# A change to a kernel

A Trainium2 kernel in Tile. Each change is traced through the code before it is run; then its result is given, and at the end why.

## The kernel

This version passes the check below. Parts that the changes do not touch are left out, as marked.

~~~python
# ... lines 1 to 13 stand in the diff
PSUM = bass.MemoryType.PSUM
BEHIND = mybir.DependencyInfo(mybir.DependencyClass.NoSync, mybir.DependencyReason.DATA)
AFTER = mybir.DependencyInfo(mybir.DependencyClass.Sync, mybir.DependencyReason.DATA)
P = 128
H = 16
DH = 8
SLOT = 32
MX = 2 * DH
BG = 4
AG = 2
# ... lines 24 to 37 stand in the diff
    tc: tile.TileContext,
    x: bass.AP,
    ctx_1024: bass.AP,
    g_xattn: bass.AP,
    g_ffn: bass.AP,
    Wqkv: bass.AP,
    bqkv: bass.AP,
    Wqkv_aux: bass.AP,
    bqkv_aux: bass.AP,
    Wo: bass.AP,
    bo: bass.AP,
    g_head: bass.AP,
    gate_w: bass.AP,
    gate_bias: bass.AP,
    We_gate: bass.AP,
    We_up: bass.AP,
    We_down: bass.AP,
    Ws_gate: bass.AP,
    Ws_up: bass.AP,
    Ws_down: bass.AP,
    out: bass.AP,
):
    nc = tc.nc
    B, S, D = x.shape
    NBLK = B // BG
    TB = BG * S
    const = ctx.enter_context(tc.tile_pool(name="const", bufs=1))
    keep = ctx.enter_context(tc.tile_pool(name="keep", bufs=1))
    dram = ctx.enter_context(tc.tile_pool(name="dram", bufs=1, space=bass.MemoryType.DRAM))
    ictx = ExitStack()
    lp = ctx.enter_context(tc.tile_pool(name="lp", bufs=2))
    fix = ctx.enter_context(tc.tile_pool(name="fix", bufs=1))
    work = ctx.enter_context(tc.tile_pool(name="work", bufs=2))
    ps_s = ctx.enter_context(tc.tile_pool(name="ps_s", bufs=3, space=PSUM))
    early = ExitStack()
    ps_m = [early.enter_context(tc.tile_pool(name="ps_m", bufs=2, space=PSUM))]
    ps_y = []
    def bank(name):
        return ps_m[-1].tile([P, 512], F32, tag="m", name=name)
    def banks(name):
        return ps_s.tile([P, 2, 512], F32, tag="s", name=name)
    def share_banks():
        early.close()
        ps_m.append(ctx.enter_context(tc.tile_pool(name="ps_m1", bufs=1, space=PSUM)))
        ps_y.append(ctx.enter_context(tc.tile_pool(name="ps_y", bufs=1, space=PSUM)))
    x_sb = [keep.tile([P, BG, D], F32, name=f"x{bg}") for bg in range(NBLK)]
    ctx_sb_of = {}
    def load_x(a):
        bg, h = divmod(a, BG // AG)
        nc.sync.dma_start(
            out=x_sb[bg][:, ts(h, AG), :],
            in_=x[a * AG : (a + 1) * AG].rearrange("b t d -> t b d"),
        )
    def load_context(a):
        if a * AG < B:
            ctx_sb_of[a] = keep.tile([P, AG, D], F32, tag="ctx", name=f"ctx{a}", bufs=2)
            nc.sync.dma_start(
                out=ctx_sb_of[a], in_=ctx_1024[a * AG : (a + 1) * AG].rearrange("b t d -> t b d")
            )
    init = ictx.enter_context(tc.tile_pool(name="init", bufs=1))
    def load_rows(src, n, name, pool=const):
        t = pool.tile([P, n], F32, name=name)
        nc.sync.dma_start(out=t, in_=src.partition_broadcast(P))
        return t
# ... lines 102 to 109 stand in the diff
        rows = bias[off : off + D].rearrange("(g r e) -> r g e", r=2, e=MX)
# ... lines 111 to 116 stand in the diff
    make_identity(nc, ident)
    warm = banks("warm")
    for n in range(WARM):
        nc.tensor.matmul(warm[:, n % 2, 0:P], ident, ident, start=True, stop=True)
    wpad = const.tile([P, 3, 2, 4, SLOT], F32, name="wpad")
    nc.gpsimd.memset(wpad, 0.0)
    mhalf = const.tile([P, BG], F32, name="mhalf")
    nc.gpsimd.memset(mhalf, -0.5)
    blk = init.tile([P, H, DH], F32, name="blk")
    nc.gpsimd.memset(blk, 1.0)
    for base, step, mult in ((0, -DH, 1), (DH - 1, DH, -1)):
        cleared = nc.gpsimd.affine_select(
            out=blk,
            in_=blk,
            compare_op=ALU.is_ge,
            fill=0.0,
            base=base,
# ... lines 134 to 140 stand in the diff
    nc.vector.tensor_reduce(
        mask, blk[:, :, 0].rearrange("p (g j) -> p j g", j=4), AX.X, ALU.add
    )
    nc.scalar.activation(init.tile([1, 1], F32, name="table"), one, AF.Tanh)
    V = nc.vector
    newest = {}
    def follow(inst, engine):
        if engine in newest:
            tc.add_manual_dep(inst.ins, newest[engine], BEHIND)
        return inst
    def ln_stats(src, mv):
        st = work.tile([P, V.BN_STATS_DIM], F32, tag="bnst", name="bnst", bufs=4)
        V.bn_stats(st, src)
        V.bn_aggr(mv, st)
    def ln_scales(mv, n, name):
        rs = work.tile([P, n], F32, tag=f"rs{n}", name=f"rs_{name}")
        nc.gpsimd.tensor_scalar(rs, mv[:, :, 1], EPS, None, ALU.add)
        k = nc.gpsimd.tensor_tensor(rs, rs, mhalf[:, 0:n], ALU.pow)
        newest["POOL"] = k.ins.name
        return rs
    def normalize(engine, dst, src, mv, rs, i):
        return engine.tensor_scalar(
            dst, src, mv[:, i, 0:1], rs[:, i : i + 1], ALU.subtract, ALU.mult
        )
    for n, (w, off) in enumerate(((wqkv_sb, 0), (wqkv_sb, D), (wqkva_sb, D))):
# ... lines 166 to 174 left out
    def clear_values(n):
        k = follow(nc.gpsimd.memset(vpads[n], 0.0), "POOL")
        tc.add_manual_dep(k.ins, cleared.ins.name, BEHIND)
# ... lines 178 to 181 left out
    def copy_some():
        for qk, bd in copies:
            for r in range(2):
                for j in range(2):
                    if j == 0 and ps_y:
                        nc.scalar.mul(bd[:, r, j, :], qk[:, r], mask[:, j : j + 1])
                    else:
                        nc.gpsimd.tensor_scalar(
                            bd[:, r, j, :], qk[:, r], mask[:, j : j + 1], None, ALU.mult
                        )
        copies.clear()
    parts = {}
    def prepare(a):
        bg, h = divmod(a, BG // AG)
        xs = x_sb[bg][:, ts(h, AG), :]
        ctx_sb = ctx_sb_of.pop(a)
        mv = work.tile([P, AG, 2], F32, tag="mv", name=f"mv{a}")
        for i in range(AG):
            ln_stats(xs[:, i, :], mv[:, i, :])
        rs = ln_scales(mv, AG, f"a{a}")
        yield
        xn = lp.tile([P, AG, D], F32, tag="xn", name=f"xn{a}")
# ... lines 204 to 210 stand in the diff
                nc.tensor.transpose(tp[:, ts((1 - n) * AG + i, P)], src[:, i, :], ident)
        nc.scalar.copy(srcT.rearrange("p k s -> p (k s)"), tp)
        load_context(a + 1)
        if a + 2 < 2 * NBLK:
            load_x(a + 2)
        yield
        qkk = [lp.tile([P, 2, AG * S], F32, tag=f"qk{n}", name=f"qk{a}_{n}") for n in range(3)]
        bds = [lp.tile([P, 2, 2, AG * S], F32, tag=f"bd{n}", name=f"bd{a}_{n}") for n in range(3)]
        vs = vpads[a % 2]
        for n, kind in ((1, 0), (0, 0), (2, 1)):
            pp = bank(f"pp{a}_{n}").rearrange("p (r s) -> p r s", r=2)
            for r in range(2):
                nc.tensor.matmul(
                    pp[:, r],
                    wpad[:, n, r].rearrange("p g e -> p (g e)"),
                    srcT[:, kind],
# ... lines 227 to 229 left out
            if a == 0 and n == 1:
                for k in range(WARM // 2):
                    nc.tensor.matmul(warm[:, k % 2, 0:P], ident, ident, start=True, stop=True)
# ... lines 233 to 240 left out
            else:
                for r in range(2):
                    k = nc.scalar.activation(
# ... lines 244 to 246 left out
                        scale=mask[:, 0:1],
# ... lines 248 to 263 left out
        for kind in range(2):
# ... lines 265 to 289 left out
    gw_sb = init.tile([E, D], F32, name="gw_sb")
# ... lines 291 to 294 left out
    bps = banks("bps")
    for n in range(3):
        for r in range(2):
            nc.tensor.matmul(
                bps[:, 0, n * 2 + r : n * 2 + r + 1],
                bpad[:, n, r].rearrange("p g e -> p (g e)"),
                one,
                start=True,
                stop=True,
            )
    V.tensor_copy(bcol.rearrange("p n r -> p (n r)"), bps[:, 0, 0:6])
    for j in range(2):
        V.tensor_scalar(bcolj[:, j], bcol, mask[:, j : j + 1], None, ALU.mult)
    next(steps)
    clear_values(0)
    next(steps)
# ... lines 311 to 316 stand in the diff
    follow(nc.scalar.activation(tgf, gf, AF.Tanh), "ACT")
    follow(
        V.tensor_scalar(gcoef[:, 1, :], gcoef[:, 1, :], HALF, HALF, ALU.mult, ALU.add), "DVE"
    )
    V.tensor_scalar(gcoef[:, 0, :], gcoef[:, 1, :], -1.0, 1.0, ALU.mult, ALU.add)
    for kind, w in enumerate((wqkv_sb, wqkva_sb)):
        V.tensor_tensor(
            wv_sb[:, kind].rearrange("p (h e) -> p h e", e=DH),
            w[:, 2 * D : 3 * D].rearrange("p (h e) -> p h e", e=DH),
            gcoef[:, kind, :].unsqueeze(2).to_broadcast([P, H, DH]),
            ALU.mult,
        )
# ... lines 329 to 334 stand in the diff
                nc.gpsimd.tensor_tensor(
                    cv[:, kind, r].rearrange("p g (j e) -> p g j e", e=DH),
                    bias.rearrange("p (g r j e) -> p r g j e", r=2, j=2, e=DH)[:, r],
                    gcoef[:, kind, :]
                    .rearrange("p (g r j) -> p r g j", r=2, j=2)[:, r]
                    .unsqueeze(3)
                    .to_broadcast([P, 4, 2, DH]),
                    ALU.mult,
                )
        cvs = init.tile([P, D], F32, name="cvs")
        nc.gpsimd.tensor_tensor(
# ... lines 346 to 348 left out
            ALU.add,
        )
        cps = bank("cps")
        nc.tensor.transpose(cps[:, 0:D], cvs, ident)
        nc.tensor.transpose(cps[:, D : D + E], gw_sb, ident[:E, :E])
        cvT = init.tile([P, D], F32, name="cvT")
        V.tensor_copy(cvT, cps[:, 0:D])
        V.tensor_copy(gwT, cps[:, D : D + E])
        bops = bank("bops")
# ... lines 358 to 363 stand in the diff
    wd_sb = keep.tile([P, NPAIR, D], F32, name="wd_sb")
    wsg_sb = keep.tile([P, F], F32, name="wsg_sb")
    wsu_sb = keep.tile([P, F], F32, name="wsu_sb")
    wsd_sb = keep.tile([F, D], F32, name="wsd_sb")
    def load_experts(e0):
        e1, p0 = e0 + 8, e0 // 2
        yield nc.sync.dma_start(
            out=wg_sb[:, e0:e1, :], in_=We_gate[e0:e1].rearrange("e d f -> d e f")
        )
        yield nc.sync.dma_start(
            out=wu_sb[:, e0:e1, :], in_=We_up[e0:e1].rearrange("e d f -> d e f")
        )
        yield nc.sync.dma_start(
            out=wd_sb[:, p0 : p0 + 4, :],
            in_=We_down[e0:e1].rearrange("(p e) f d -> (e f) p d", e=2),
        )
    def load_shared():
        yield nc.sync.dma_start(out=wsg_sb, in_=Ws_gate)
        yield nc.sync.dma_start(out=wsu_sb, in_=Ws_up)
# ... lines 383 to 389 stand in the diff
        qkk, vs, bds = parts[a]
        return b, kind, i, qkk[0], qkk[1 + kind], vs[:, kind], bds[0], bds[1 + kind]
    nm_of = {}
# ... lines 393 to 399 stand in the diff
                p0 = g * SLOT
                mm = nc.tensor.matmul(
                    sp[g // 2][:, g % 2, 2 * r : 2 * r + 2, :],
                    q[p0 : p0 + SLOT, r, ts(i, S)],
                    kbd[p0 : p0 + SLOT, r, :, ts(i, S)],
                    start=True,
                    stop=True,
                )
        reached[u] = mm.ins.name
        for gp in range(2):
            V.tensor_reduce(
                nm[:, :, 2 * gp : 2 * gp + 2, MX].rearrange("p b g -> p g b"),
                sp[gp],
                AX.X,
# ... lines 414 to 416 left out
        nm_of[u] = nm
    qa_of = {}
    def queries(u):
        b, kind, i, q, k, v, qbd, kbd = unit_parts(u)
        nm = nm_of.pop(u)
# ... lines 422 to 433 left out
    def softmax(u):
        b, kind, i, q, k, v, qbd, kbd = unit_parts(u)
        qa = qa_of.pop(u)
        st = [banks(f"st{u}_{gp}").rearrange("p g (n s) -> p g n s", s=S) for gp in range(2)]
        for r in range(2):
            for g in range(4):
                p0 = g * SLOT
                nc.tensor.matmul(
                    st[g // 2][:, g % 2, 2 * r : 2 * r + 2, :],
                    k[p0 : p0 + SLOT, r, ts(i, S)],
                    qa[p0 : p0 + SLOT, r],
# ... lines 445 to 448 left out
        for gp in range(2):
            pt = work.tile([P, 2, 4, S], F32, tag="pt", name=f"pt{u}_{gp}", bufs=3)
            nc.scalar.activation(pt, st[gp], AF.Exp, scale=1.0 / math.sqrt(DH))
            p_of[u].append(pt)
    osb_of = {}
    def values(u):
        b, kind, i, q, k, v, qbd, kbd = unit_parts(u)
        pt = p_of.pop(u)
        op = bank(f"op{u}").rearrange("p (n s) -> p n s", s=S)
        for r in range(2):
            for j in range(2):
                for g in range(4):
                    nc.tensor.matmul(
                        op[g * SLOT : (g + 1) * SLOT, r],
                        v[:, i, g, 2 * r + j, :],
                        pt[g // 2][:, g % 2, 2 * r + j, :],
                        start=j == 0,
# ... lines 466 to 472 stand in the diff
        ot = bank(f"ot{b}")
        for n in range(4):
            nc.tensor.transpose(ot[:, ts(n, S)], osb[:, n, :], ident)
# ... lines 476 to 482 stand in the diff
            rd.unsqueeze(3).to_broadcast([P, H, 2, DH]),
            ALU.mult,
        )
        return at.rearrange("p n j e -> p (n j e)")
    def mix(b, af):
        mt = bank(f"mt{b}")
        for kind in range(2):
            nc.tensor.matmul(
                mt[:, 0:S], af[:, ts(kind, D)], ident, start=kind == 0, stop=kind == 1
            )
        msb = work.tile([P, S], F32, tag="msb", name=f"msb{b}")
        nc.scalar.copy(msb, mt[:, 0:S])
        return msb
    def project(b, msb):
        bg, i = divmod(b, BG)
        yp = bank(f"yp{b}")
        nc.tensor.matmul(yp[:, 0:D], msb, wo_sb, start=True, stop=True)
# ... lines 500 to 510 stand in the diff
            if i == 1:
                yield False
        yield True
# ... lines 514 to 520 stand in the diff
        lg = bank(f"lg{t}")
        for i in range(BG):
            nc.tensor.matmul(lg[:, ts(i, E)], xt[:, ts(i, P)], gwT, start=True, stop=True)
        s = new([BG, E], "sc")
# ... lines 525 to 533 stand in the diff
        yield False
        v = sb.rearrange("p t (g m) -> p (t g) m", g=NG)
        G = BG * NG
        hi, lo = new([G, 4], "hi4"), new([G, 4], "lo4")
        V.tensor_tensor(hi, v[:, :, 0:4], v[:, :, 4:8], ALU.max)
        V.tensor_tensor(lo, v[:, :, 0:4], v[:, :, 4:8], ALU.min)
        for m in (2, 1):
            h2, l2, mn = new([G, m], f"hi{m}"), new([G, m], f"lo{m}"), new([G, m], f"mn{m}")
# ... lines 542 to 546 left out
            if m == 2:
                yield False
        gs = new([BG, NG], "gs")
        V.tensor_tensor(gs.rearrange("p t g -> p (t g)"), hi[:, :, 0], lo[:, :, 0], ALU.add)
        yield False
        other = gs.unsqueeze(2).to_broadcast([P, BG, NG, NG])
        own = gs.unsqueeze(3).to_broadcast([P, BG, NG, NG])
        gt, eq = new([BG, NG, NG], "gt"), new([BG, NG, NG], "eq")
        V.tensor_tensor(gt, other, own, ALU.is_gt)
        V.tensor_tensor(eq, other, own, ALU.is_equal)
        yield False
        V.tensor_tensor(eq, eq, lower.unsqueeze(1).to_broadcast([P, BG, NG, NG]), ALU.mult)
        V.tensor_tensor(gt, gt, eq, ALU.add)
        yield False
        gm = new([G], "gm")
        V.tensor_reduce(gm, gt.rearrange("p t i j -> p (t i) j"), AX.X, ALU.add)
        V.tensor_scalar(gm, gm, float(TG), None, ALU.is_lt)
        pen = new([G], "pen")
        V.tensor_scalar(pen, gm, BIG, -BIG, ALU.mult, ALU.add)
        yield False
        V.tensor_tensor(v, v, gm.unsqueeze(2).to_broadcast([P, G, E // NG]), ALU.mult)
        V.tensor_tensor(v, v, pen.unsqueeze(2).to_broadcast([P, G, E // NG]), ALU.add)
        yield False
        sel = new([BG, E], "sel")
        for i in range(BG):
            top = rt.tile([P, TOPK], F32, tag="top", name=f"top{t}_{i}", bufs=4)
            V.max(top, sb[:, i, :])
            V.match_replace(sel[:, i, :], top, sb[:, i, :], -3.3e38)
# ... lines 575 to 581 stand in the diff
        V.tensor_reduce(den, tw, AX.X, ALU.add)
        V.tensor_scalar(den, den, 1e-20, None, ALU.add)
# ... lines 584 to 625 stand in the diff
            sums[t] = ps_y[0].tile([P, TB], F32, tag="y", name=f"y{t}")
        nc.tensor.matmul(
            sums[t],
            wd_sb[:, n, :] if n < NPAIR else wsd_sb,
            h if n < NPAIR else h[0:F],
            start=n == NPAIR,
            stop=n == NPAIR - 1,
        )
        if n == NPAIR - 1:
            ysb = hp.tile([P, TB], F32, tag="th", name=f"ysb{t}", bufs=3)
            w = TB // 2 if t == NBLK - 1 else TB
            for k in range(TB // w):
                nc.scalar.activation(
                    ysb[:, ts(k, w)], sums[t][:, ts(k, w)], AF.Identity, scale=tgf
                )
            ended.append((t, ysb, w // P))
    ended = []
    def finish(t, ysb, w):
        yt = bank(f"yt{t}")
        for k in range(BG // w):
            for i in range(k * w, (k + 1) * w):
                nc.tensor.transpose(yt[:, ts(i, P)], ysb[:, ts(i, P)], ident)
            xs = x_sb[t][:, ts(k, w), :]
            V.tensor_tensor(
                xs.rearrange("p t d -> p (t d)"),
                yt[:, ts(k, w * P)],
                xs.rearrange("p t d -> p (t d)"),
                ALU.add,
            )
# ... lines 655 to 669 stand in the diff
    takes_bank = False
    outputs = iter(())
    def route_some(n, free=False):
        nonlocal routed, takes_bank
        for _ in range(n):
            if not routing or takes_bank and not free:
                return
            free = False
            takes_bank = next(routing[0], None)
            if takes_bank is None:
                routing.pop(0)
                routed += 1
                if routed == 1:
                    share_banks()
    def use_bank():
        if ended:
            finish(*ended.pop(0))
        else:
            route_some(1, True)
    def output(b, osb):
        at = divide(b, osb)
        yield
        msb = mix(b, at)
        yield
        project(b, msb)
        if b % BG == BG - 1:
            routing.append(route(b // BG))
    def more(it):
        next(it, None)
    tc_order = ExitStack()
    tc_order.enter_context(
        tc.manual_schedule(
            engines={
                mybir.EngineType.PE,
                mybir.EngineType.Activation,
                mybir.EngineType.DVE,
                mybir.EngineType.Pool,
# ... lines 707 to 713 stand in the diff
        if u % UA == 0 and 0 < u:
            steps = prepare(u // UA + 1) if u < NU - UA else iter(())
        mixed = bool(ps_y)
        if 0 <= u - 1 < NU:
            queries(u - 1)
        if u == 0:
            first, steps = steps, prepare(1)
            more(steps)
            more(steps)
        if u < NU:
            scores_max(u)
        if u == 0:
            finish_gates()
            more(first)
            ictx.close()
# ... lines 729 to 734 stand in the diff
                in_=lower,
                compare_op=ALU.is_gt,
                fill=0.0,
                base=0,
                pattern=[[1, NG], [-1, NG]],
# ... lines 740 to 747 stand in the diff
            more(steps)
            copy_some()
        osb = values(u - 2) if 0 <= u - 2 < NU else None
        if osb is not None:
            outputs = output((u - 2) // 2, osb)
        if 0 <= u - 1 < NU:
            softmax(u - 1)
        if not mixed:
            more(outputs)
            route_some(1)
            if k == 0 < u:
                more(steps)
            if u:
                more(steps)
            copy_some()
            route_some(2)
            if k % 2 == 0:
                use_bank()
            continue
        add_up()
        if k % 2 == 0:
            more(outputs)
        elif k == 1:
            more(steps)
# ... lines 772 to 778 stand in the diff
        elif k == 2:
            more(steps)
        else:
            use_bank()
# ... lines 783 to 789 stand in the diff
        else:
            more(steps)
# ... lines 792 to 811 stand in the diff
    "x",
    "ctx_1024",
    "g_xattn",
    "g_ffn",
    "L0_xattn_Wqkv",
    "L0_xattn_bqkv",
    "L0_xattn_Wqkv_aux",
# ... lines 819 to 832 left out
def kernel(**inputs):
# ... lines 834 to 840 left out
    for name in _INS:
        a = _np.ascontiguousarray(inputs[name])
        arrays[f"in_{name}_dram"] = a
        args.append(
            nc.dram_tensor(
# ... lines 846 to 848 left out
    for i, (shape, dtype) in enumerate(_OUTS):
        dt = _mybir.dt.from_np(_np.dtype(dtype))
        args.append(nc.dram_tensor(f"out_{i}_dram", shape, dt, kind="ExternalOutput").ap())
# ... lines 852 to 856 left out
~~~

## The check

Each version is built for the chip and then run in the instruction-level simulator with its race detector on. The run must end, and the outputs must be finite and agree with the reference within bounds. A version can fail by a data race, a semaphore race, a deadlock, NaN or inf, wrong values, a read of memory that it has not written, or a refusal by the build. The simulator fills memory that was never written with NaN and refuses most reads of bytes that still belong to an earlier tile. Tile gives a tile its slot at its first write; tiles of one tag take their slots in the order in which the code first writes them, while other ready work may be reordered; a deadlock over slots is found when the kernel is built.

## Change 1, to the kernel above

~~~diff
--- before.py
+++ after.py
@@ -1,13 +1,16 @@
 import math
 from contextlib import ExitStack
 from functools import partial
+from itertools import islice
 import concourse.bass as bass
 import concourse.tile as tile
 from concourse import mybir
-from concourse.bass import ts
+from concourse.bass import IndirectOffsetOnAxis, ds, ts
 from concourse.masks import make_identity
 from concourse._compat import with_exitstack
 F32 = mybir.dt.float32
+I32 = mybir.dt.int32
+U32 = mybir.dt.uint32
 AF = mybir.ActivationFunctionType
 ALU = mybir.AluOpType
 AX = mybir.AxisListType
@@ -24,14 +27,23 @@
 E = 64
 F = 64
 NPAIR = E // 2
-PQ = 2
+PQ = 1
+S0 = 1
+ROUNDS = (3, 3)
+DUE = 46
+MORE = 9
 LAG = 2
 WARM = 16
 NG, TG, TOPK = 8, 4, 8
+EG = E // NG
+GP = EG // 2
+ST = 128
+QS = 4
 ROUTE_SCALE = 2.5
 HALF = 0.5
 BIG = 3.0e38
 EPS = 1e-5
+ROUND = 12582912.0
 @with_exitstack
 def gated_block_kernel(
     ctx: ExitStack,
@@ -102,8 +114,8 @@
     bpad = init.tile([1, 3, 2, 4, SLOT], F32, name="bpad")
     nc.vector.memset(bpad, 0.0)
     nc.vector.memset(bpad[:, 1:3, :, :, MX : MX + 1], 1.0)
-    wqkv_sb = const.tile([P, 3 * D], F32, name="wqkv_sb")
-    wqkva_sb = const.tile([P, 3 * D], F32, name="wqkva_sb")
+    wqkv_sb = init.tile([P, 3 * D], F32, name="wqkv_sb")
+    wqkva_sb = init.tile([P, 3 * D], F32, name="wqkva_sb")
     load_x(0)
     nc.scalar.dma_start(out=wqkv_sb, in_=Wqkv)
     for n, (bias, off) in enumerate(((bqkv, 0), (bqkv, D), (bqkv_aux, D))):
@@ -111,6 +123,22 @@
         nc.sync.dma_start(out=bpad[:, n, :, :, 0:MX], in_=rows.unsqueeze(0))
     nc.scalar.dma_start(out=wqkva_sb, in_=Wqkv_aux)
     load_context(0)
+    NW = D + E
+    NT = [-(-(n * TB * TG // ST + NG - 1) // QS) * QS for n in ROUNDS]
+    NQ = [n // QS for n in NT]
+    xslot = [dram.tile([n * ST, NW], F32, tag=f"xs{c}", name=f"xslot{c}") for c, n in enumerate(NT)]
+    yslot = [dram.tile([n * ST, D], F32, tag=f"ys{c}", name=f"yslot{c}") for c, n in enumerate(NT)]
+    S1 = S0 + sum(ROUNDS)
+    between = keep.tile([1, 1], F32, name="between")
+    zero = keep.tile([P, NW], F32, name="zero")
+    nc.gpsimd.memset(zero, 0.0)
+    def clear_slots():
+        for c, n in enumerate(NT):
+            rows = xslot[c].rearrange("(a p r) d -> a p r d", p=P, r=8)
+            for a in range(n * ST // P // 8):
+                yield nc.sync.dma_start(
+                    out=rows[a], in_=zero.unsqueeze(1).to_broadcast([P, 8, NW])
+                )
     one = init.tile([1, 1], F32, name="one")
     nc.vector.memset(one, 1.0)
     ident = const.tile([P, P], F32, name="ident")
@@ -134,7 +162,7 @@
             pattern=[[step, H], [0, DH]],
             channel_multiplier=mult,
         )
-    nmpads = [fix.tile([P, 4, 4, SLOT], F32, name=f"nm{n}") for n in range(3)]
+    nmpads = [fix.tile([P, 4, 4, SLOT], F32, name=f"nm{n}") for n in range(2)]
     for t in nmpads:
         nc.vector.memset(t, 0.0)
     mask = const.tile([P, 4], F32, name="mask")
@@ -204,7 +232,7 @@
         for i in range(AG):
             normalize(nc.gpsimd if a else V, xn[:, i, :], xs[:, i, :], mv, rs, i)
         yield
-        srcT = lp.tile([P, 2, AG * S], F32, tag="srcT", name=f"srcT{a}")
+        srcT = lp.tile([P, 2, AG * S], F32, tag="srcT", name=f"srcT{a}", bufs=1)
         tp = bank(f"tp{a}")
         for n, src in enumerate((ctx_sb, xn)):
             for i in range(AG):
@@ -311,6 +339,7 @@
     next(steps)
     tgx = const.tile([P, 1], F32, name="tgx")
     tgf = const.tile([P, 1], F32, name="tgf")
+    tgf2 = const.tile([P, 1], F32, name="tgf2")
     gcoef = init.tile([P, 2, H], F32, name="gcoef")
     follow(nc.scalar.activation(gcoef[:, 1, :], gh, AF.Tanh, scale=HALF), "ACT")
     follow(nc.scalar.activation(tgx, gx, AF.Tanh), "ACT")
@@ -329,6 +358,7 @@
     next(steps)
     def finish_gates():
         V.tensor_scalar(wo_sb, wo_sb, tgx, None, ALU.mult)
+        V.tensor_scalar(tgf2, tgf, 2.0, None, ALU.mult)
         cv = init.tile([P, 2, 2, 4, MX], F32, name="cv")
         for kind, bias in enumerate((bv_bc, bva_bc)):
             for r in range(2):
@@ -358,6 +388,40 @@
         nc.tensor.matmul(bops[:, 0:D], cvT, wo_sb, start=True, stop=True)
         V.scalar_tensor_tensor(tgbo, bo_bc, tgx, bops[:, 0:D], ALU.mult, ALU.add)
     gwT = const.tile([P, E], F32, name="gwT")
+    ones = const.tile([P, P], F32, name="ones")
+    before = const.tile([P, P], F32, name="before")
+    number = const.tile([P, NG], F32, name="number")
+    tcol = const.tile([P, 1], F32, name="tcol")
+    def count_tables():
+        nc.gpsimd.memset(ones, 1.0)
+        nc.gpsimd.affine_select(
+            out=before,
+            in_=ones,
+            compare_op=ALU.is_gt,
+            fill=0.0,
+            base=0,
+            pattern=[[1, P]],
+            channel_multiplier=-1,
+        )
+        nc.gpsimd.iota(
+            number, [[1, NG]], base=0, channel_multiplier=0, allow_small_or_imprecise_dtypes=True
+        )
+        nc.gpsimd.iota(
+            tcol, [[P, 1]], base=0, channel_multiplier=1, allow_small_or_imprecise_dtypes=True
+        )
+        for c in range(len(ROUNDS)):
+            for k in state[c]:
+                nc.gpsimd.memset(state[c][k], 0.0)
+    place, table, state = [], [], []
+    for c, n in enumerate(ROUNDS):
+        place.append(keep.tile([P, n * BG, TG], U32, name=f"place{c}"))
+        table.append(keep.tile([1, P], I32, name=f"table{c}"))
+        state.append(
+            {
+                k: keep.tile([P, w], F32, tag=f"st_{k}{c}", name=f"{k}{c}")
+                for k, w in (("cnt", NG), ("tiles", NG), ("off", NG), ("used", 1), ("owner", NG))
+            }
+        )
     lower = const.tile([P, NG, NG], F32, name="lower")
     wg_sb = keep.tile([P, E, F], F32, name="wg_sb")
     wu_sb = keep.tile([P, E, F], F32, name="wu_sb")
@@ -383,7 +447,10 @@
         yield nc.sync.dma_start(out=wsd_sb, in_=Ws_down)
     weight_loads = [partial(load_experts, e0) for e0 in range(0, E, 8)] + [load_shared]
     mv2 = [keep.tile([P, BG, 2], F32, tag=f"mv2_{i}", name=f"mv2_{i}") for i in range(NBLK)]
-    w_dram = [dram.tile([E, TB], F32, tag=f"wd{t}", name=f"w_dram{t}") for t in range(NBLK)]
+    w_dram = {
+        t: dram.tile([E, TB], F32, tag=f"wd{t}", name=f"w_dram{t}")
+        for t in (*range(S0), *range(S1, NBLK))
+    }
     def unit_parts(u):
         b, kind = divmod(u, 2)
         a, i = divmod(b, AG)
@@ -393,7 +460,7 @@
     reached = {}
     def scores_max(u):
         b, kind, i, q, k, v, qbd, kbd = unit_parts(u)
-        nm = nmpads[u % 3]
+        nm = nmpads[u % 2]
         sp = [banks(f"sp{u}_{gp}").rearrange("p g (n s) -> p g n s", s=S) for gp in range(2)]
         for r in range(2):
             for g in range(4):
@@ -466,7 +533,7 @@
                         stop=j == 1,
                     )
         if kind == 0:
-            osb_of[b] = work.tile([P, 4, S], F32, tag="osb", name=f"osb{b}")
+            osb_of[b] = work.tile([P, 4, S], F32, tag="osb", name=f"osb{b}", bufs=1)
         nc.scalar.copy(osb_of[b][:, 2 * kind : 2 * kind + 2, :], op[:, 0:2])
         return osb_of.pop(b) if kind else None
     def divide(b, osb):
@@ -476,7 +543,7 @@
         oh = ot.rearrange("p (n e) -> p n e", e=SLOT)
         rd = work.tile([P, H, 2], F32, tag="rd", name=f"rd{b}")
         V.reciprocal(rd, oh[:, :, MX : MX + 2])
-        at = work.tile([P, H, 2, DH], F32, tag="at", name=f"at{b}")
+        at = work.tile([P, H, 2, DH], F32, tag="at", name=f"at{b}", bufs=1)
         V.tensor_tensor(
             at,
             oh[:, :, 0:MX].rearrange("p n (j e) -> p n j e", e=DH),
@@ -500,11 +567,19 @@
         V.tensor_tensor(x_sb[bg][:, i, :], yp[:, 0:D], x_sb[bg][:, i, :], ALU.add)
         ln_stats(x_sb[bg][:, i, :], mv2[bg][:, i, :])
     xT = {}
+    scatters = [[] for _ in ROUNDS]
+    to_scatter = []
+    def scatter_some(n):
+        for _ in range(min(n, len(to_scatter))):
+            f, *a = to_scatter.pop(0)
+            f(*a)
     def route(t):
         def new(shape, tag):
             return rt.tile([P, *shape], F32, tag=tag, name=f"{tag}_{t}")
         rs = ln_scales(mv2[t], BG, f"r{t}")
-        xn = new([BG, D], "xn2")
+        sparse = S0 <= t < S1
+        row = rt.tile([P, BG, NW], F32, tag="row", name=f"row{t}", bufs=2)
+        xn = row[:, :, 0:D]
         yield False
         for i in range(BG):
             normalize(nc.gpsimd, xn[:, i, :], x_sb[t][:, i, :], mv2[t], rs, i)
@@ -514,7 +589,7 @@
         tp = bank(f"xtp{t}")
         for i in range(BG):
             nc.tensor.transpose(tp[:, ts(i, P)], xn[:, i, :], ident)
-        xt = rt.tile([P, TB], F32, tag="xT", name=f"xT{t}", bufs=2)
+        xt = rt.tile([P, TB], F32, tag="xTs" if sparse else "xT", name=f"xT{t}")
         xT[t] = xt
         nc.scalar.copy(xt, tp)
         yield True
@@ -525,9 +600,19 @@
         sf = s.rearrange("p t e -> p (t e)")
         nc.scalar.activation(sf, lg[:, 0 : BG * E], AF.Exp, scale=-1.0)
         yield False
+        if sparse:
+            h = hidden(t, NPAIR)
+            yield False
         V.tensor_scalar(sf, sf, 1.0, None, ALU.add)
         V.reciprocal(s[:, 0:2], s[:, 0:2])
-        yield False
+        yield sparse
+        if sparse:
+            y = bank(f"sh{t}")
+            for i in range(BG):
+                nc.tensor.matmul(y[:, ts(i, D)], h[0:F, ts(i, P)], wsd_sb, start=True, stop=True)
+            xs = x_sb[t].rearrange("p t d -> p (t d)")
+            V.scalar_tensor_tensor(xs, y, tgf, xs, ALU.mult, ALU.add)
+            yield False
         V.reciprocal(s[:, 2:4], s[:, 2:4])
         sb = new([BG, E], "sb")
         V.tensor_tensor(sb, s, gb_bc.unsqueeze(1).to_broadcast([P, BG, E]), ALU.add)
@@ -575,7 +660,7 @@
             if i % 2:
                 yield False
         V.tensor_tensor(sel, sel, sb, ALU.not_equal)
-        tw = new([BG, E], "tw")
+        tw = row[:, :, D:NW]
         V.tensor_tensor(tw, sel, s, ALU.mult)
         yield False
         den = new([BG], "den")
@@ -584,42 +669,267 @@
         V.reciprocal(den, den)
         yield False
         V.tensor_tensor(tw, tw, den.unsqueeze(2).to_broadcast([P, BG, E]), ALU.mult)
-        V.tensor_scalar(tw, tw, HALF * ROUTE_SCALE, None, ALU.mult)
+        V.tensor_scalar(tw, tw, ROUTE_SCALE * (HALF if t < S1 else 1.0), None, ALU.mult)
+        if sparse:
+            yield from find_places(t, gm, row, new)
+            return
         yield True
         wp = bank(f"wp{t}")
         for i in range(BG):
             nc.tensor.transpose(wp[0:E, ts(i, P)], tw[:, i, :], ident)
-        wT = rt.tile([E, TB], F32, tag="wT", name=f"wT{t}")
-        nc.scalar.copy(wT, wp[0:E, :])
-        nc.sync.dma_start(out=w_dram[t], in_=wT)
-        load_weights(t, 0)
+        wT = rt.tile([P, TB], F32, tag="wT", name=f"wT{t}")
+        nc.scalar.copy(wT[0:E], wp[0:E, :])
+        nc.sync.dma_start(out=w_dram[t], in_=wT[0:E])
+    def find_places(t, gm, row, new):
+        c = 0
+        while t - S0 >= sum(ROUNDS[: c + 1]):
+            c += 1
+        t0 = S0 + sum(ROUNDS[:c])
+        st = state[c]
+        sel = gm.rearrange("p (t g) -> p t g", g=NG)
+        pf = new([BG, NG], "pf")
+        V.tensor_copy(pf[:, 0], sel[:, 0])
+        for i in range(1, BG):
+            V.tensor_tensor(pf[:, i], pf[:, i - 1], sel[:, i], ALU.add)
+        yield True
+        pp = bank(f"pos{t}")[:, 0 : (BG + 1) * NG].rearrange("p (t e) -> p t e", e=NG)
+        nc.tensor.matmul(pp[:, 0:BG], before, sel, start=True, stop=False)
+        nc.tensor.matmul(pp[:, 1:BG], ones, pf[:, 0 : BG - 1], start=False, stop=True)
+        nc.tensor.matmul(pp[:, BG], ones, pf[:, BG - 1], start=True, stop=True)
+        pos = new([BG + 1, NG], "pos")
+        V.tensor_copy(pos, pp)
+        yield False
+        nxt, up, more = new([NG], "nxt"), new([NG], "up"), new([NG], "more")
+        V.tensor_tensor(nxt, pos[:, BG], st["cnt"], ALU.add)
+        V.tensor_scalar(up, nxt, 1.0 / ST, 0.5 - 0.5 / ST, ALU.mult, ALU.add)
+        V.tensor_scalar(up, up, ROUND, None, ALU.add)
+        V.tensor_scalar(up, up, ROUND, None, ALU.subtract)
+        V.tensor_tensor(more, up, st["tiles"], ALU.subtract)
+        end, base = new([NG], "end"), new([NG], "base")
+        V.tensor_tensor_scan(end, ones[:, 0:NG], more, st["used"], ALU.mult, ALU.add)
+        V.tensor_tensor(base, end, more, ALU.subtract)
+        yield False
+        offn, thr, shift, diff = (new([NG], k) for k in ("offn", "thr", "shift", "diff"))
+        V.tensor_tensor(offn, base, st["tiles"], ALU.subtract)
+        V.tensor_scalar(offn, offn, float(ST), None, ALU.mult)
+        V.scalar_tensor_tensor(thr, st["tiles"], float(ST), st["cnt"], ALU.mult, ALU.subtract)
+        V.tensor_tensor(shift, st["cnt"], offn, ALU.add)
+        V.tensor_tensor(diff, st["off"], offn, ALU.subtract)
+        yield False
+        def every(a):
+            return a.unsqueeze(1).to_broadcast([P, BG, NG])
+        key, low = new([BG, NG], "key"), new([BG, NG], "low")
+        V.tensor_tensor(low, pos[:, 0:BG], every(thr), ALU.is_lt)
+        V.tensor_tensor(key, pos[:, 0:BG], every(shift), ALU.add)
+        V.tensor_tensor(low, low, every(diff), ALU.mult)
+        V.tensor_tensor(key, key, low, ALU.add)
+        V.scalar_tensor_tensor(key, key, 1.0, sel, ALU.add, ALU.mult)
+        yield False
+        tops = new([BG, TOPK], "tops")
+        for i in range(BG):
+            V.max(tops[:, i, :], key[:, i, :])
+        i0 = (t - t0) * BG
+        V.tensor_scalar(place[c][:, i0 : i0 + BG, :], tops[:, :, 0:TG], -1.0, None, ALU.add)
+        def scatter(i, r):
+            nc.gpsimd.memset(between, 0.0)
+            k = nc.gpsimd.indirect_dma_start(
+                out=xslot[c],
+                out_offset=IndirectOffsetOnAxis(ap=place[c][:, i0 + i, r : r + 1], axis=0),
+                in_=row[:, i, :],
+                in_offset=None,
+            ).ins
+            tc.declare_no_dep(k, group=f"scatter{c}", reason="a place holds one token")
+            tc.add_to_no_dep_group(f"scatter{c}", k)
+            scatters[c].append(k.name)
+        yield False
+        to_scatter.extend((scatter, i, r) for i in range(BG) for r in range(TG))
+        V.scalar_tensor_tensor(diff, more, 0.0, diff, ALU.is_gt, ALU.mult)
+        V.tensor_tensor(st["off"], st["off"], diff, ALU.subtract)
+        V.tensor_copy(st["cnt"], nxt)
+        V.tensor_copy(st["tiles"], up)
+        V.tensor_copy(st["used"], end[:, NG - 1 : NG])
+        own = st["owner"]
+        V.scalar_tensor_tensor(own, base, tcol, own, ALU.is_le, ALU.add)
+        V.scalar_tensor_tensor(own, end, tcol, own, ALU.is_gt, ALU.add)
+        if t + 1 < t0 + ROUNDS[c]:
+            return
+        owner, oc = new([NG], "ownr"), new([1], "oc")
+        V.scalar_tensor_tensor(owner, own, float(ROUNDS[c]), number, ALU.subtract, ALU.mult)
+        V.tensor_reduce(oc, owner, AX.X, ALU.add)
+        yield True
+        orow = bank(f"orow{c}")
+        nc.tensor.matmul(orow[0:1, 0:P], oc, ident, start=True, stop=True)
+        V.tensor_copy(table[c], orow[0:1, 0:P])
     cws = {}
     def load_weights(t, n):
-        cw = hp.tile([P, PQ, TB], F32, tag="cw", name=f"cw{t}_{n}", bufs=3)
-        rows = w_dram[t].rearrange("(n p e) t -> n e p t", p=PQ, e=2)
+        cw = hp.tile([P, TB], F32, tag="cw", name=f"cw{t}_{n}", bufs=3)
         for e in range(2):
             nc.sync.dma_start(
-                out=cw[e * F : (e + 1) * F], in_=rows[n, e].partition_broadcast(F)
+                out=cw[e * F : (e + 1) * F], in_=w_dram[t][2 * n + e].partition_broadcast(F)
             )
         cws[t, n] = cw
+    def shaped(h, gate):
+        return h if len(gate.shape) == 2 else h.rearrange("p (e f) -> p e f", e=EG)
+    def silu_times(name, m, gu, gate, alone, h):
+        th = hp.tile([P, TB], F32, tag="th", name=f"th{name}", bufs=3)
+        if alone:
+            nc.scalar.activation(th[0:m], gu[0:m, 0], AF.Silu)
+        else:
+            nc.scalar.activation(th[0:m], gu[0:m, 0], AF.Tanh, scale=HALF)
+            V.scalar_tensor_tensor(th[0:m], th[0:m], 1.0, gu[0:m, 0], ALU.add, ALU.mult)
+        V.tensor_tensor(th[0:m], gu[0:m, 1], th[0:m], ALU.mult)
+        if gate is None:
+            nc.gpsimd.tensor_scalar(h[0:m], th[0:m], 1.0 if alone else HALF, None, ALU.mult)
+        elif alone:
+            V.tensor_tensor(shaped(h, gate), shaped(th, gate), gate, ALU.mult)
+        else:
+            nc.gpsimd.tensor_tensor(shaped(h, gate), shaped(th, gate), gate, ALU.mult)
+        return h
     def hidden(t, n):
         m = P if n < NPAIR else F
-        if n % PQ == 0 and n < NPAIR and (n // PQ + 1) * PQ < NPAIR:
-            load_weights(t, n // PQ + 1)
+        if n == NPAIR and not S0 <= t < S1:
+            for k in range(2):
+                load_weights(t, k)
+        elif n + 2 < NPAIR:
+            load_weights(t, n + 2)
         gu = banks(f"gu{t}_{n}")
         for i, (wr, ws) in enumerate(((wg_sb, wsg_sb), (wu_sb, wsu_sb))):
             lhsT = wr[:, 2 * n : 2 * n + 2, :].rearrange("p e f -> p (e f)") if n < NPAIR else ws
             nc.tensor.matmul(gu[0:m, i], lhsT, xT[t], start=True, stop=True)
-        th = hp.tile([P, TB], F32, tag="th", name=f"th{t}_{n}", bufs=3)
-        nc.scalar.activation(th[0:m], gu[0:m, 0], AF.Tanh, scale=HALF)
-        V.scalar_tensor_tensor(th[0:m], th[0:m], 1.0, gu[0:m, 0], ALU.add, ALU.mult)
-        V.tensor_tensor(th[0:m], gu[0:m, 1], th[0:m], ALU.mult)
-        h = hp.tile([P, TB], F32, tag="h", name=f"h{t}_{n}", bufs=LAG + 1)
-        if n < NPAIR:
-            nc.gpsimd.tensor_tensor(h, th, cws[t, n // PQ][:, n % PQ, :], ALU.mult)
+        gate = cws.pop((t, n)) if n < NPAIR else None
+        if S0 <= t < S1:
+            h = rt.tile([P, TB], F32, tag="wT", name=f"hs{t}")
         else:
-            nc.gpsimd.tensor_scalar(h[0:m], th[0:m], HALF, None, ALU.mult)
-        return h
+            h = hp.tile([P, TB], F32, tag="h", name=f"h{t}_{n}", bufs=LAG + 1)
+        return silu_times(f"{t}_{n}", m, gu, gate, alone, h)
+    rows_of, parts_of = {}, {}
+    def load_rows_of(c, q):
+        if q >= NQ[c]:
+            return
+        xq = rt.tile([P, QS, NW], F32, tag="xq", name=f"xq{c}_{q}")
+        k = nc.sync.dma_start(
+            out=xq,
+            in_=xslot[c][q * QS * P : (q + 1) * QS * P].rearrange("(a p) d -> p a d", p=P),
+        ).ins
+        for name in scatters[c]:
+            tc.add_manual_dep(k, name, AFTER)
+        rows_of[c, q] = xq
+    def begin_tiles(c, q):
+        xq = rows_of.pop((c, q))
+        v = [
+            nc.tensor.value_load(
+                table[c][0:1, q * QS + a : q * QS + a + 1], min_val=0, max_val=NG - 1
+            )
+            for a in range(QS)
+        ]
+        tp = banks(f"xq{c}_{q}t")
+        for a in range(QS):
+            nc.tensor.transpose(tp[:, 0, ts(a, P)], xq[:, a, 0:D], ident)
+        for a in range(QS):
+            w = xq[:, a, D:NW].rearrange("p (g e) -> p g e", e=EG)
+            nc.tensor.matmul(
+                tp[:, 1, ts(a, EG)],
+                ident,
+                w[:, ds(v[a], 1), :].rearrange("p o e -> p (o e)"),
+                start=True,
+                stop=True,
+            )
+        xt = rt.tile([P, QS * P], F32, tag="xqT", name=f"xqT{c}_{q}", bufs=2)
+        nc.scalar.copy(xt, tp[:, 0])
+        wq = rt.tile([P, QS, EG], F32, tag="wq", name=f"wq{c}_{q}", bufs=2)
+        nc.scalar.copy(wq.rearrange("p a e -> p (a e)"), tp[:, 1, 0 : QS * EG])
+        parts_of[c, q] = [xt, wq, v, None]
+    def group_hidden(c, q, n):
+        if n == 0:
+            parts_of[c, q][3] = alone
+        xt, wq, v, later = parts_of[c, q]
+        gu = banks(f"gu{c}_{q}_{n}")
+        for i, w in enumerate((wg_sb, wu_sb)):
+            w = w.rearrange("p (g e) f -> p g (e f)", g=NG)
+            nc.tensor.matmul(
+                gu[:, i],
+                xt[:, ts(n, P)],
+                w[:, ds(v[n], 1), :].rearrange("p o f -> p (o f)"),
+                start=True,
+                stop=True,
+            )
+        h = hp.tile([P, TB], F32, tag="h", name=f"h{c}_{q}_{n}", bufs=LAG + 1)
+        gate = wq[:, n, :].unsqueeze(2).to_broadcast([P, EG, F])
+        return silu_times(f"{c}_{q}_{n}", P, gu, gate, later, h)
+    def group_turn(c, q, n, h):
+        ht = banks(f"ht{c}_{q}_{n}")
+        for p in range(GP):
+            nc.tensor.transpose(ht[:, 0, ts(p, P)], h[:, ts(p, P)], ident)
+        hs = rt.tile([P, GP * P], F32, tag="hT", name=f"hT{c}_{q}_{n}", bufs=2)
+        nc.scalar.copy(hs, ht[:, 0])
+        return hs
+    def group_down(c, q, n, hs):
+        if n == 0:
+            sums[c, q] = ps_y[0].tile([P, TB], F32, tag="y", name=f"y{c}_{q}")
+        xt, wq, v, later = parts_of[c, q]
+        w = wd_sb.rearrange("p (g n) d -> p g n d", g=NG)
+        for p in range(GP):
+            nc.tensor.matmul(
+                sums[c, q][:, ts(n, D)],
+                hs[:, ts(p, P)],
+                w[:, ds(v[n], 1), p, :].rearrange("p o d -> p (o d)"),
+                start=p == 0,
+                stop=p == GP - 1,
+            )
+        if n < QS - 1:
+            return
+        yo = hp.tile([P, QS * D], F32, tag="th", name=f"yo{c}_{q}", bufs=3)
+        nc.scalar.activation(yo, sums[c, q], AF.Identity, scale=tgf2 if later else tgf)
+        nc.sync.dma_start(
+            out=yslot[c][q * QS * P : (q + 1) * QS * P].rearrange("(a p) d -> p a d", p=P),
+            in_=yo.rearrange("p (a d) -> p a d", a=QS),
+        )
+        del parts_of[c, q]
+        if q == NQ[c] - 1:
+            to_gather.extend([None] * 6 + list(gathers(c)))
+    to_gather = []
+    def gather_some(n):
+        while to_gather and n:
+            n -= 1
+            f = to_gather.pop(0)
+            while f and not f():
+                f = to_gather.pop(0) if to_gather else None
+    def gathers(c):
+        t0 = S0 + sum(ROUNDS[:c])
+        def gather(k, n, r):
+            if n == r == 0:
+                k["yg"] = work.tile([P, 2, TG, D], F32, tag="pt", name=f"yg{c}_{k['i']}", bufs=3)
+            nc.gpsimd.indirect_dma_start(
+                out=k["yg"][:, n, r, :],
+                out_offset=None,
+                in_=yslot[c],
+                in_offset=IndirectOffsetOnAxis(
+                    ap=place[c][:, 2 * k["i"] + n, r : r + 1], axis=0
+                ),
+            )
+            return True
+        def add(k):
+            yg = k["yg"]
+            V.tensor_tensor(yg[:, :, 0:2], yg[:, :, 0:2], yg[:, :, 2:4], ALU.add)
+            V.tensor_tensor(yg[:, :, 0], yg[:, :, 0], yg[:, :, 1], ALU.add)
+            t, i = divmod(t0 * BG + 2 * k["i"], BG)
+            xs = x_sb[t][:, i : i + 2, :]
+            V.tensor_tensor(xs, yg[:, :, 0], xs, ALU.add)
+            b0 = t * BG + i
+            nc.sync.dma_start(out=out[b0 : b0 + 2].rearrange("b t d -> t b d"), in_=xs)
+            return False
+        last = None
+        for i in range(ROUNDS[c] * BG // 2):
+            k = {"i": i}
+            for n in range(2):
+                for r in range(TG):
+                    yield partial(gather, k, n, r)
+                if n == 0 and last:
+                    yield partial(add, last)
+            last = k
+        yield lambda: True
+        yield lambda: True
+        yield partial(add, last)
     sums = {}
     def down(t, n, h):
         if n == NPAIR:
@@ -655,15 +965,54 @@
             b0 = t * BG + k * w
             nc.sync.dma_start(out=out[b0 : b0 + w].rearrange("b t d -> t b d"), in_=xs)
     waiting = []
-    todo = [(t, n) for t in range(NBLK) for n in (NPAIR, *range(NPAIR))]
+    todo = [("all", t, n) for t in range(S0) for n in (NPAIR, *range(NPAIR))]
+    for c in range(len(ROUNDS)):
+        for q in range(NQ[c]):
+            for n in range(GP):
+                todo.append(("part", c, q, n))
+    todo += [("all", t, n) for t in range(S1, NBLK) for n in (NPAIR, *range(NPAIR))]
     routed = 0
+    alone = False
+    clock = 0
+    begun = {}
+    def round_begins():
+        nonlocal clock
+        clock += 1
+        for c in range(len(ROUNDS)):
+            if routed < S0 + sum(ROUNDS[: c + 1]) or to_scatter and c not in begun:
+                continue
+            at = clock - begun.setdefault(c, clock)
+            if at == 1:
+                load_rows_of(c, 0)
+            elif at == 4:
+                begin_tiles(c, 0)
+                load_rows_of(c, 1)
+    def ready(job):
+        if job[0] == "all":
+            return job[1] < routed
+        return job[1] in begun and clock - begun[job[1]] >= 7
     def pair():
-        if todo and todo[0][0] < routed:
-            t, n = todo.pop(0)
-            waiting.append((t, n, hidden(t, n)))
+        if todo and ready(todo[0]):
+            kind, *job = todo.pop(0)
+            if kind == "all":
+                waiting.append((job, hidden(*job)))
+            else:
+                waiting.append((job, group_hidden(*job)))
+                c, q, n = job
+                if n == 0 and q + 1 < NQ[c]:
+                    begin_tiles(c, q + 1)
+                    load_rows_of(c, q + 2)
+    turned = []
     def add_up(lag=LAG):
+        if turned:
+            job, hs = turned.pop()
+            group_down(*job, hs)
         if len(waiting) > lag:
-            down(*waiting.pop(0))
+            job, h = waiting.pop(0)
+            if len(job) == 2:
+                down(*job, h)
+            else:
+                turned.append((job, group_turn(*job, h)))
     NU = 2 * B
     UA = 2 * AG
     routing = []
@@ -707,7 +1056,30 @@
             }
         )
     )
+    clear = clear_slots()
+    credit = 0.0
+    def plan(u):
+        nonlocal credit
+        if not todo or not ready(todo[0]):
+            return ()
+        if todo[0][0] == "all":
+            left, due = sum(j[:2] == todo[0][:2] for j in todo), DUE
+        else:
+            left, due = sum(j[:2] == todo[0][:2] for j in todo), NU + MORE
+        credit += min(4.0, left / max(1, due - u))
+        n = int(credit)
+        credit -= n
+        return ((), (1,), (0, 2), (0, 1, 2), (0, 1, 2, 3))[n]
+    def some_pair(there):
+        if there:
+            pair()
+        scatter_some(1)
+        round_begins()
+        gather_some(1)
     for u in range(NU + 5):
+        if 10 <= u:
+            for k in islice(clear, 1):
+                tc.add_manual_dep(k.ins, reached[min(u, NU) - 1], AFTER)
         if 1 <= u <= len(weight_loads):
             for k in weight_loads[u - 1]():
                 tc.add_manual_dep(k.ins, reached[u - 1], AFTER)
@@ -729,6 +1101,7 @@
             rt = ctx.enter_context(tc.tile_pool(name="rt", bufs=1))
             hp = ctx.enter_context(tc.tile_pool(name="hp", bufs=2))
             clear_values(1)
+            count_tables()
             nc.gpsimd.memset(lower, 1.0)
             nc.gpsimd.affine_select(
                 out=lower,
@@ -740,8 +1113,9 @@
                 channel_multiplier=0,
             )
         k = u % UA
+        turns = plan(u) if mixed else ()
         if mixed:
-            pair()
+            some_pair(0 in turns)
         elif k % 2 == 0:
             more(outputs)
         else:
@@ -772,7 +1146,7 @@
         else:
             use_bank()
         route_some(2)
-        pair()
+        some_pair(1 in turns)
         add_up()
         if k % 2:
             more(outputs)
@@ -783,7 +1157,7 @@
         if k == 0:
             more(steps)
         route_some(1)
-        pair()
+        some_pair(2 in turns)
         add_up()
         if k % 2 == 0:
             more(outputs)
@@ -792,20 +1166,24 @@
         if k == 0:
             more(steps)
         route_some(1)
-        pair()
+        some_pair(3 in turns)
         if k == 3:
             more(steps)
         elif k % 2 == 0:
             use_bank()
         copy_some()
         add_up()
+    alone = True
     while todo:
-        pair()
+        some_pair(True)
         add_up()
         use_bank()
-        route_some(1)
+        route_some(2)
+        if todo and todo[0][0] == "all":
+            gather_some(1)
     while waiting:
         add_up(0)
+    gather_some(len(to_gather))
     finish(*ended.pop())
     tc_order.close()
 _INS = [
~~~

### Trace

1. Hunks in order.
 - Constants: PQ=1, S0=1, ROUNDS=(3,3), ST=128, QS=4, EG=8, GP=4.
 - `wqkv_sb` and `wqkva_sb` move to `init`. DRAM `xslot`/`yslot` and `clear_slots` are new. `nmpads` goes 3→2; `srcT`, `osb` and `at` get one slot.
 - `tgf2`, the counting tables, `place`/`table`/`state`.
 - `route` gains a sparse branch, `row` (2 slots), `xTs`, and `wT` shared with `hs`. `find_places`, `scatter`.
 - `cw` halves per tile. `silu_times`, `load_rows_of` (tag `xq`, one slot), `begin_tiles`, `group_hidden`, `group_turn`, `group_down`, `gathers` (tag `pt`).
 - Job list, `round_begins`, `plan`, main loop and tail.

2. Sizes. The names suggest B=32, so NBLK=8 and NU=64; the exact B is not printed. TB=512. NT = ceil((3*512*4/128+7)/4)*4 = ceil(55/4)*4 = 56, NQ=14. Ceilings over 8 groups sum to at most 48+7=55 tiles, so 56 hold them. `clear_slots` yields 56*128/1024 = 7 DMAs per round, all rows covered.

3. Does a scatter outrun a clear? Clears are traced at u=10..16 for c=0 and 17..23 for c=1. Block 1 enters `routing` after b=7, about u=18; block 4 after b=19, about u=42. Scatters are traced later than the clears of their tensor. `declare_no_dep` names only the group `scatter{c}`, which holds scatters alone, so the clear-to-scatter edge stays. Scatters hit different rows if places are unique (step 5). The Trainium skill's DMA page requires unique indices within one DMA; each scatter has one place column, one per token.

4. Who orders the row loads after scatters? `for name in scatters[c]: tc.add_manual_dep(k, name, AFTER)`, and `to_scatter and c not in begun` keeps a round from beginning until all are issued. All 48 names exist at the first load. Closed.

5. Place arithmetic. `before[p,j]`=1 for j>p, giving the exclusive count. `up` is nxt/128+0.496: nxt=128 rounds to 1, 129 gives 1.504 and rounds to 2, 0 gives 0. The scan starts at `used`; `base=end-more`. For pos<thr, key = pos+cnt+off; otherwise pos+cnt+offn. `off` becomes offn only when more>0. Slots are distinct. `(key+1)*sel` leaves four positive values, `V.max` puts them first, and minus 1 returns the place. Correct values, all below 7168.

6. PSUM bits in `pos`: the first matmul starts over columns 0:BG, the second adds at 1:BG with start=False (bits set there), the third starts at BG. The last start clears bits of the bank, not data, and nothing accumulates afterwards. In `group_down` each n runs p=0..3 to its end before the next start. Closed by the skill's PSUM page.

7. `table`: for a tile in [base,end) both comparisons are true, otherwise exactly one. Over three blocks, minus 3, this is 1 for the owning group and 0 elsewhere; times `number` gives the group, and an unused tile gives 0. The index is within 0..7, matching `max_val=NG - 1`. Unused slots hold zeros from the clears, so no NaN rises.

8. Shapes in a tile: `xt` [d, tokens] against w[:, g] [d,512] gives [tokens, e f]. The gate is [P,8] broadcast over 64. Four transposes give [(e f), tokens], and `wd_sb` pair g*4+p matches "(g n)". The output is [tokens,D] in column block n. `yslot` has all 14*512 rows written before gathers, which are appended at q==13.

9. Scale factors. Before the tail: (1+tanh)*gate*up is 2·silu, the weight has HALF, and the scale is `tgf`. With `later`, Silu times HALF weights gets `tgf2`. `later` is fixed at n==0, so a quad is never mixed. Block 7 uses weight 1.0 and needs `alone`; its jobs stand last, behind c=1, whose jobs start only in the tail (step 10). Consistent.

10. Tag `xq` has one slot, and both rounds use it. Would round 1 load before round 0 ends? If `begin_tiles(1,0)` were traced before the last read of round 0 rows, PE order and slot order would cross and deadlock. Trace block 6: project(27) is at u=58. Bank-taking steps run only from `use_bank` (k=0 twice, k=2 once, k=3 once). Counting yields: y3 at u=60, y5 at 62, y7 at 63, y13 at 65, y19 and y20 at 66, y21 at 67, y26 in u=68; the end comes at u=68, routed=7. Its 16 scatters enter in u=68; 3 leave then, and 13 remain. So c=1 begins in tail iteration 13, loads in 14, and runs `begin_tiles(1,0)` in 17. Round 0 has 56 jobs paced to NU+MORE=73 from u=50, leaving 10 after u=68; the last `begin_tiles(0,13)` comes at job (0,12,0), around tail iteration 1 to 5. There is a margin of about ten iterations, so no cross.

11. Other single slots. `osb`: at odd u `divide` transposes it in the same u, before `values` of the next unit writes. `at`: mix(b) precedes divide(b+1). `srcT`: `more(first)` precedes the third step of prepare(1); how many yields remain in prepare(0) is in lines left out, but `first` is not advanced again in printed lines, so that call must finish its values. `nmpads` u%2: `queries(u-1)` precedes `scores_max(u)`.

12. `cw` with three slots: `hidden(t,n)` loads n+2, while n and n+1 are live and n-1 was already read. First loads come at n==NPAIR, after `w_dram` is written, because `job[1] < routed`. `row`: row t+2 is written long after row t's scatters are issued. `yg` uses `pt` after attention ends, with two live of three. `turned` is emptied before `down(7,…)` writes the next `y` tile, so one `ps_y` slot suffices.

13. PSUM: 6+1+1 = 8 banks, as before. SBUF: added about 6 KiB `row` less 3 for `xn2` and `tw`, 3 `xq`, 4 `xqT`, 4 `hT`, about 4 of tables and state; freed 6 in `cw`, 2 `nm`, 3 `wqkv`, 2 `srcT`, 2 `osb`, 1 `at`. The growth is small; the total cannot be formed. `wqkv_sb` in `init` has its reads before `ictx.close()`: `wpad` and `wv_sb` are built beforehand.

14. Engines: the gpsimd products read `th` and `wq` in SBUF; all PSUM reads are on V or ScalarE, with one PSUM input each. fp32 to int32 outputs land in SBUF. Dynamic slices are free-dimension offsets of PE operands.

15. Weighing: no certain fault appears. The riskiest access is `xq1_0` in the single `xq` slot, closed by the margin counted in step 10. The next risks are SBUF space and the builder's view of the no-dep group. The forecast is a pass.

Verdict before the run: it passes the check (chance of passing: 77 in 100).

### Result

The version passed the check.

## Why change 1 passed

A near version deadlocked:

~~~text
DeadlockException: Deadlock detected!
Tile ctx10_3528 (needed by I-3529, InstDMACopy from kernel.py::106) is waiting for a slot of tag 'ctx' of pool 'keep' (bufs=2); all of that tag's slots are held by ctx8_2611, ctx9_3079.
Tile nt26_2747 (needed by I-2748, InstMatmult from kernel.py::491) is waiting for a slot of tag 'm' of pool 'ps_m1' (bufs=1); all of that tag's slots are held by pos1_2739.
Tile cw0_13_2951 (needed by I-2952, InstDMACopy from kernel.py::767) is waiting for a slot of tag 'cw' of pool 'hp' (bufs=3); all of that tag's slots are held by cw0_10_2621, cw0_11_2715, cw0_12_2828.
[cut]
~~~

From that version to this one:

~~~diff
--- before.py
+++ after.py
@@ -697,7 +697,7 @@
         nc.tensor.matmul(pp[:, 1:BG], ones, pf[:, 0 : BG - 1], start=False, stop=True)
         nc.tensor.matmul(pp[:, BG], ones, pf[:, BG - 1], start=True, stop=True)
-        yield False
         pos = new([BG + 1, NG], "pos")
         V.tensor_copy(pos, pp)
+        yield False
         nxt, up, more = new([NG], "nxt"), new([NG], "up"), new([NG], "more")
         V.tensor_tensor(nxt, pos[:, BG], st["cnt"], ALU.add)
~~~

The easiest place to break is the single bank of tag `m` after `share_banks()` (pool `ps_m1`, `bufs=1`). `find_places` writes `pos{t}` with three matmuls, and its only reader is `V.tensor_copy(pos, pp)`. Here that copy is traced before the next `yield False`, so no other bank user comes between on PE or DVE.

The near version yielded first. Its message names `pos1_2739` as holder and `nt26_2747`, needed by a matmul, as waiter. That name is printed nowhere; likely it is the bank of `queries(26)`, whose body is left out. `queries(u - 1)` opens turn 27, and `scores_max(27)` follows. PE and DVE keep written order under `tc.manual_schedule`. The score matmuls of unit 27 therefore stand behind the blocked matmul, their `V.tensor_reduce` waits for them, and the postponed copy stands behind that reduce on DVE. The copy alone frees the bank: a cycle. The waits for `ctx10_3528` and `cw0_13_2951` are likely consequences.

The rule comes from the code and the message: with one slot under fixed engine order, the last reader must not stand on its engine behind work that waits for a later user of the slot. `yield True` before the bank is taken protects only the taking. The build found the cycle, so the near version yielded no program.

On a chip. No chip run of this version is shown, and a pass in the simulator leaves that open.

The trace in hindsight. The forecast was right. Yet the deciding hold was never tested: step 6 examined only the written-bits of `pos`, and steps 11 and 12 went through other single slots without asking who takes tag `m` between the matmuls and `V.tensor_copy(pos, pp)`. Step 10 noted that bank-taking steps come from `use_bank` but did not ask when the bank is given back. Step 10 rests on a B inferred from names, step 11 on left-out lines for `srcT`, and step 13 formed no total. The pass settles the space doubt for the build and the slot doubts about `xq`, `srcT` and the other single slots.

To carry over. When a generator step takes a tile from a tag with one slot under fixed engine order, check that the tile's last reader is traced before a yield at which another user of the tag can run; a yield ahead of the bank's first write does not cover its release.
